# A change to a kernel

A Trainium2 kernel in Tile for eight cores. Each change is traced through the code before it is run; then its result is given, and at the end why.

## The inputs

From the reference program:

~~~python
kernel_name = 'mk_prb_d1_jaxref_r4_74323e'
~~~

The reference program's inputs, by name, type and shape, before any split over the cores:

~~~text
L0_attn_x: bfloat16 [4, 1024, 512]
L0_attn_Wq: bfloat16 [512, 512]
L0_attn_Wk: bfloat16 [512, 512]
L0_attn_Wv: bfloat16 [512, 512]
L0_attn_Wo: bfloat16 [512, 512]
L0_attn_rms_w: bfloat16 [512]
L0_ffn_W_syn: bfloat16 [2048, 512]
L0_ffn_b_syn: bfloat16 [2048]
L0_ffn_W_out: bfloat16 [512, 2048]
L0_ffn_b_out: bfloat16 [512]
L0_ffn_gamma: bfloat16 [512]
L0_ffn_beta: bfloat16 [512]
~~~

## The kernel

This version passes the check below. Parts that the changes do not touch are left out, as marked.

~~~python
import numpy as np
import ml_dtypes
from contextlib import ExitStack
from concourse import mybir, bass
from concourse.libnrt import (
    TRN2_NUM_CORES_PER_NODE as NODE,
    PhysicalAddress,
    get_dma_mask_from_physical,
    logical_to_physical_core_id,
)
from concourse.kernels.custom_comms.operand import DstId, remote_transfer
F32 = mybir.dt.float32
I32 = mybir.dt.int32
BF = mybir.dt.bfloat16
F16 = mybir.dt.float16
A = mybir.AluOpType
# ... lines 17 to 20 left out
P = 128
NT = 4
D = 512
N = 2048
KSEL = 204
CTR = 197.0
FACTORS = (1.0, 0.8, 0.5)
DENS = 359.0
WARM = 11
CFG = dict(
# ... lines 31 to 42 stand in the diff
    prep=[391.6, -374.4, 170.1, 19.8],
    state=[98.2],
    z=[504.0, 139.5, 135.0, -227.4],
    top=[51.6, 143.1, 7.3, 25.2],
    ffn=[280.1, 409.8, -49.6, -10.7],
    score=[24.1, 28.0, -48.2, -35.3],
    att=[-249.3, -72.6, -219.3, -438.5],
    resid=[311.7],
# ... lines 51 to 71 stand in the diff
    return {
        "L0_attn_x": (("core_a", "core_b"), "hbm", None),
        "L0_ffn_W_syn": (c8, None),
        "L0_ffn_W_out": (None, c8),
        "L0_ffn_b_syn": (c8,),
    }
def _tables():
    bf = ml_dtypes.bfloat16
    slopes = 2.0 ** (-0.5 * (np.arange(16) + 1.0))
    r = np.exp(-slopes)
# ... lines 82 to 86 left out
    dm = np.zeros((P, 4, 4, P))
# ... lines 88 to 90 left out
    for g in range(4):
        for b in range(4):
            h = b * 4 + g
            dm[:, g, b, :] = np.where(diff >= 0, r[h] ** np.maximum(diff, 0), 0.0)
# ... lines 95 to 98 left out
    return dict(
        rot=rot.astype(np.float32),
        f32t=f32t.astype(np.float32),
        bft=np.concatenate([qd.reshape(P, 512), dm.reshape(P, 2048)], axis=1).astype(bf),
        idm=np.eye(P).astype(np.float16),
        idb=np.eye(P).astype(bf),
    )
class Step:
    __slots__ = ("eng", "dur", "deps", "fn", "acq", "rel", "prio", "lat", "users", "level", "end", "at", "idx")
class Plan:
    LAT = 0.15
    def __init__(self):
        self.steps = []
    def op(self, eng, dur, deps, fn, acq=(), rel=(), prio=0.0, lat=None):
        s = Step()
        s.eng, s.dur, s.deps, s.fn, s.acq, s.rel, s.prio = eng, dur, list(deps), fn, list(acq), list(rel), prio
        s.lat = self.LAT if lat is None else lat
        s.users, s.level, s.end, s.at, s.idx = [], 0.0, None, None, len(self.steps)
        for d in s.deps:
            d.users.append(s)
        self.steps.append(s)
# ... lines 120 to 122 left out
        s.at, s.end = at, at
# ... lines 124 to 128 left out
def kernel(tc, ins, outs):
# ... lines 130 to 133 left out
    V, S, G, T = nc.vector, nc.scalar, nc.gpsimd, nc.tensor
    es = ExitStack()
    with es:
        sb = es.enter_context(tc.sbuf_pool(name="sb", bufs=1))
# ... lines 138 to 140 left out
        pmm = es.enter_context(tc.psum_pool(name="pmm", bufs=4))
# ... lines 142 to 144 left out
        es.enter_context(tc.manual_schedule(engines={ET.PE, ET.Activation, ET.DVE, ET.Pool, ET.SP}))
        def after(inst, dep):
            tc.add_manual_dep(inst.ins, dep.ins.name, mybir.DependencyInfo(mybir.DependencyClass.Sync, mybir.DependencyReason.DATA), reason="order")
        def flat(t):
            return t.rearrange("p a b -> p (a b)")
# ... lines 150 to 153 left out
        xt = sb.tile([P, NT, 512], BF, name="xt")
        xv = x[0].rearrange("(t p) d -> p t d", p=P)
        ws = early.tile([P, 2, 512], BF, name="ws")
        nc.sync.dma_start(out=ws[:], in_=ins["L0_ffn_W_syn"].rearrange("(a p) d -> p a d", p=P))
        S.dma_start(out=xt[:, 0:1, :], in_=xv[:, 0:1, :])
        idm = sb.tile([P, P], F16, name="idm")
        S.dma_start(out=idm[:], in_=tb["idm"][:, :])
        S.activation(warm[:], warm[:], AF.Sqrt)
        W = {nm: early.tile([P, 4, 512], BF, name="W" + nm) for nm in ("q", "k", "v")}
        def load_w(nm):
            return nc.sync.dma_start(out=W[nm][:], in_=ins["L0_attn_W" + nm].rearrange("(k p) n -> p k n", p=P))
        load_w("q")
        nc.sync.dma_start(out=xt[:, 1:2, :], in_=xv[:, 1:2, :])
        wo_ = early.tile([P, 4, 256], BF, name="wo_")
        bcol = sb.tile([P, 2], BF, name="bcol")
        with nc.allow_non_contiguous_dma(reason="small"):
            S.dma_start(out=bcol[:], in_=ins["L0_ffn_b_syn"].rearrange("(a p) -> p a", p=P))
        f32t = sb.tile([P, 161], F32, name="f32t")
# ... lines 172 to 179 stand in the diff
        G.memset(kvb[:], 0.0)
        wz = sb.tile([P, 512], BF, name="wz")
        V.memset(wz[:], 0.0)
        wps = pmm.tile([P, 512], F32, name="wps", tag="mm")
        for i in range(WARM):
            T.matmul(wps[:], lhsT=wz[:, 0:P], rhs=wz[:], start=True, stop=True)
        ms = sb.tile([P, 2], F32, name="ms")
        ms2 = sb.tile([P, 1], F32, name="ms2")
        mall = sb.tile([P, 8, 2], F32, name="mall")
        mall2 = sb.tile([P, 8, 1], F32, name="mall2")
# ... lines 190 to 193 left out
        def spread(cc, i, dst, src, acq):
            inc = cc.remote_dma_broadcast_einops(dst, src, remote_sem=cc.sems[i], repeat="R p f -> S p R f")
            cc.wait_inc(cc.sems[i], inc, acquire=[acq])
        phys_of = [[logical_to_physical_core_id(lg, k, trn_type="TRN2") for lg in range(NODE)] for k in range(2)]
        def to_rank0(cc, i, dst, src):
            n = NODE if phys_of[0] == phys_of[1] else 4 * NODE
            for arm in tc.SwitchCoreId([ET.Pool], n=n):
                rank = arm.logical % 8
                ps = arm.pa.phys
                pd = phys_of[arm.node_id_4 & 1][arm.logical - rank]
                pa = PhysicalAddress.from_phys(pd)
                mask = get_dma_mask_from_physical(ps, pd)
# ... lines 206 to 224 left out
        idb = sb.tile([P, P], BF, name="idb")
# ... lines 226 to 233 left out
        bft = sb.tile([P, 512 + 2048], BF, name="bft")
        qd = bft[:, 0:512]
        dm = bft[:, 512:2560].rearrange("p (a b) -> p a b", a=4)
        W["o"] = sb.tile([P, 4, 512], BF, name="Wo")
        rw = sb.tile([P, 4], BF, name="rw")
        rowb = {nm: sb.tile([P, 512], BF, name="row_" + nm) for nm in ("b_out", "beta", "gamma")}
        def late_loads(dep):
            after(load_w("v"), dep)
            nc.sync.dma_start(out=bft[:], in_=tb["bft"][:, :])
            for nm in ("b_out", "beta", "gamma"):
                nc.sync.dma_start(out=rowb[nm][:], in_=ins["L0_ffn_" + nm].rearrange("(o n) -> o n", o=1).broadcast_to([P, 512]))
# ... lines 245 to 249 left out
        plan = Plan()
        op, ext = plan.op, plan.ext
        PE, AC, DV, PO = "PE", "ACT", "DVE", "POOL"
# ... lines 253 to 255 left out
        B = {}
        def f():
            B["sum_i"] = V.tensor_reduce(ms[:, 0:1], ws[:, 0, :], axis=X, op=A.add, apply_absolute_value=True)
        o_s1 = op("DVE", 0.6, [e_ws], f, prio=1000)
        def f():
            junk = early.tile([P, 1024], BF, name="junk")
            B["junk"] = junk
            S.activation(junk[:, 0:512], ws[:, 1, :], AF.Abs, accum_out=ms[:, 1:2])
        o_s2 = op("ACT", 0.6, [e_ws], f, prio=1000)
        def f():
            spread(ca, 0, mall[:], ms[:], mall[:])
            mid_loads(B["sum_i"])
# ... lines 268 to 274 left out
        e_bft, e_row, e_wo = ext(20.0), ext(21.5), ext(23.0)
# ... lines 276 to 278 left out
        xn = sb.tile([P, NT, 512], F16, name="xn")
        nmr = sb.tile([P, NT], F32, name="nmr")
        xnT = sb.tile([P, 5, 512], F16, name="xnT")
# ... lines 282 to 287 left out
        qk = sb.tile([P, NT, 1024], BF, name="qk")
        v = sb.tile([P, NT, 512], BF, name="v")
# ... lines 290 to 295 left out
        qkT = sb.tile([P, NT, 8, P], BF, name="qkT")
        qdT = sb.tile([P, NT, 512], BF, name="qdT")
# ... lines 298 to 302 left out
        def f():
            V.tensor_reduce(msum[:, 0:1], mall[:].rearrange("p r f -> p (r f)"), axis=X, op=A.add)
        o_msum = op(DV, 0.1, [e_mall], f, prio=1000)
        def f():
            B["pS"] = psm.tile([P, 1], F32, name="pS", tag="sm")
            T.matmul(B["pS"][:], lhsT=ones32[:], rhs=msum[:, 0:1], start=True, stop=True)
# ... lines 309 to 320 left out
        def f():
            bound(0)
            scale(0)
        o_hp = op(DV, 0.15, [o_pS], f, rel=["sm"], prio=1000)
        q5 = sb.tile([P, 2, 2], F32, name="q5")
        def f():
            w5 = ws[:, :, 511:512].rearrange("p a o -> p (a o)")
            signs(G, q5[:, 0, :], q5[:, 1, :], w5, 0)
            G.tensor_tensor(q5[:, 0, :], q5[:, 0, :], q5[:, 1, :], op=A.subtract)
# ... lines 330 to 332 left out
        for a in range(2):
# ... lines 334 to 343 left out
            if a == 0:
                def f():
                    G.tensor_scalar(bq[:], bcol[:], rs[:], 0.0, op0=A.mult, op1=A.add)
                o_bq = op(PO, 0.3, [o_t], f, prio=995)
            def f(a=a):
                q = B["q", a]
                V.scalar_tensor_tensor(q[:], q[:], q5[:, 0, a:a + 1], B["neg", a][:], op0=A.subtract, op1=A.subtract)
            o_t = op(DV, 0.6, [o_t, o_q5], f, prio=990 - a)
            def f(a=a):
                V.tensor_copy(B["q", a][:, 511:512], bq[:, a:a + 1])
            o_t = op(DV, 0.1, [o_t, o_bq], f, prio=990 - a)
            def f(a=a):
                B["tw", a] = tr = ptr.tile([P, 4, P], F16, name="trw", tag="tr")
                for k in range(4):
                    T.transpose(tr[:, k, :], B["q", a][:, k * P:(k + 1) * P], idm[:])
            o_x = op(PE, 0.43, [o_t], f, acq=["tr"], prio=990)
            def f(a=a):
                B["mine_i", a] = (V.tensor_copy if a else S.copy)(mine[a][:], flat(B["tw", a][:]))
            o_x = op(DV if a else AC, 0.33 if a else 0.48, [o_x], f, rel=["tr"], prio=990)
            def f(a=a):
                spread(ca, 2 + a, evs[:, a].rearrange("p r b c -> p r (b c)"), mine[a][:], evs[:, a])
            o_b = op(PO, 0.1, [o_x], f, prio=990, lat=0.6)
            o_evs.append(op("NET", 2.95, [o_b], None, lat=1.0, prio=600))
            if a == 1:
                def f():
                    late_loads(B["mine_i", 1])
                op("SP", 0.1, [o_b], f)
                e_W["v"] = op("NET", 1.6, [o_b, o_evs[1]], None, prio=500, lat=0.95)
        def f():
            S.activation(B["junk"][:], flat(wo_[:]), AF.Abs, accum_out=ms2[:])
        o_s = op("ACT", 1.04, [e_w2], f, prio=CFG["tern1"][0])
        def f():
            spread(ca, 1, mall2[:], ms2[:], mall2[:])
        o_s = op(PO, 0.1, [o_s], f, prio=CFG["tern1"][0], lat=0.5)
        o_s = op("NET", 0.1, [o_s], None, lat=1.3)
        def f():
            V.tensor_reduce(msum[:, 1:2], mall2[:].rearrange("p r f -> p (r f)"), axis=X, op=A.add)
        o_s = op(DV, 0.1, [o_s], f, prio=CFG["tern1"][0])
        def f():
            B["pS"] = psm.tile([P, 1], F32, name="pS", tag="sm")
            T.matmul(B["pS"][:], lhsT=ones32[:], rhs=msum[:, 1:2], start=True, stop=True)
        o_s = op(PE, 0.1, [o_s], f, acq=["sm"], prio=CFG["tern1"][0])
        def f():
            bound(1)
            scale(1)
            V.tensor_tensor(so[:], sl[:], scl[:, 1:2], op=A.mult)
        o_s = op(DV, 0.35, [o_s, o_bq], f, rel=["sm"], prio=CFG["tern1"][0])
        E, eng = (PO, G) if CFG["tern_pool"] else (DV, V)
        neg2 = early.tile([P, 1024], F16, name="neg2")
        B["q", 2] = q2 = early.tile([P, 1024], F16, name="qt2")
        o_t = [o_s]
        for hh in range(2):
            def f(eng=eng, hh=hh):
                cc = slice(512 * hh, 512 * hh + 512)
                signs(eng, q2[:, cc], neg2[:, cc], flat(wo_[:])[:, cc], 1)
                eng.tensor_tensor(q2[:, cc], q2[:, cc], neg2[:, cc], op=A.subtract)
            o_t.append(op(E, 5.1 if E == PO else 0.9, [o_t[-1]], f, prio=CFG["tern1"][0]))
        o_t = o_t[-1]
        ev_i = []
        for hh in range(2):
            def f(hh=hh):
                q3 = B["q", 2][:].rearrange("p (a c) -> p a c", a=4)
                B["tw", 2, hh] = tr = ptr.tile([P, 4, P], F16, name="trw", tag="tr")
                for n in range(4):
                    T.transpose(tr[:, n, :], q3[:, n, hh * P:hh * P + P], idm[:])
            o_x = op(PE, 0.43, [o_t], f, acq=["tr"], prio=CFG["tern1"][0])
            def f(hh=hh):
                (S.copy if hh else V.tensor_copy)(mine[2][:, 512 * hh:512 * hh + 512], flat(B["tw", 2, hh][:]))
            ev_i.append(op(AC if hh else DV, 0.48 if hh else 0.33, [o_x], f, rel=["tr"], prio=CFG["tern1"][0]))
        def f():
            spread(ca, 4, evo[:].rearrange("p r a b -> p r (a b)"), mine[2][:], evo[:])
        o_b = op(PO, 0.1, ev_i, f, prio=CFG["tern1"][0], lat=0.6)
        o_evo = op("NET", 5.9, [o_b], None, lat=2.0)
        o_xT, o_proj, o_xp = [], [], []
        for t in range(NT):
            def f(t=t):
                V.bn_stats(st[:, t, :], xt[:, t, :])
                V.bn_aggr(mv[:, t, :], st[:, t, :])
            a1 = op(DV, 0.8, [e_x[t]], f)
            def f(t=t):
                S.activation(rstd[:, t:t + 1], mv[:, t:t + 1, 1], AF.Sqrt, bias=epsc[:])
            a2 = op(AC, 0.2, [a1], f)
            if t in CFG["xn_act"]:
                def f(t=t):
                    V.reciprocal(rstd[:, t:t + 1], rstd[:, t:t + 1])
                    V.scalar_tensor_tensor(nmr[:, t:t + 1], mv[:, t, 0:1], -1.0, rstd[:, t:t + 1], op0=A.mult, op1=A.mult)
                a3 = op(DV, 0.25, [a2], f)
                def f(t=t):
                    S.activation(xn[:, t, :], xt[:, t, :], AF.Identity, bias=nmr[:, t:t + 1], scale=rstd[:, t:t + 1])
                a3 = op(AC, 0.5, [a3], f)
            else:
                def f(t=t):
                    V.reciprocal(rstd[:, t:t + 1], rstd[:, t:t + 1])
                    V.tensor_scalar(xn[:, t, :], xt[:, t, :], mv[:, t, 0:1], rstd[:, t:t + 1], op0=A.subtract, op1=A.mult)
                a3 = op(DV, 0.55, [a2], f)
            def f(t=t):
                G.tensor_copy(xz[:, t, 0:127], xn[:, t, 384:511])
            a3b = op(PO, 0.3, [a3], f)
            def f(t=t):
                B["tx", t] = tr = ptr.tile([P, 5, P], F16, name="trx", tag="tr")
                for k in range(4):
                    T.transpose(tr[:, k, :], xn[:, t, k * P:(k + 1) * P], idm[:])
                T.transpose(tr[:, 4, :], xz[:, t, :], idm[:])
            a4 = op(PE, 0.4, [a3, a3b], f, acq=["tr"])
            o_xp.append(a4)
            def f(t=t):
                S.copy(xnT[:, :, t * P:(t + 1) * P], B["tx", t][:])
            a5 = op(AC, 0.6, [a4], f, rel=["tr"])
            o_xT.append(a5)
            pr = {}
            for nm in ("q", "k", "v"):
                def f(t=t, nm=nm):
                    B["pq", t, nm] = ps = pmm.tile([P, 512], F32, name="pq", tag="mm")
                    for k in range(4):
                        T.matmul(ps[:], lhsT=xnT[:, k, t * P:(t + 1) * P], rhs=W[nm][:, k, :], start=(k == 0), stop=(k == 3))
                m = op(PE, 1.06 if t else 1.3, [a5, e_W[nm]], f, acq=["mm"], prio=CFG["proj"][t])
                dve = [t, nm] in CFG["proj_dve"]
                def f(t=t, nm=nm, dve=dve):
                    dst = v[:, t, :] if nm == "v" else qk[:, t, (nm == "k") * 512:(nm == "k") * 512 + 512]
                    (V.tensor_copy if dve else S.copy)(dst, B["pq", t, nm][:])
                pr[nm] = op(DV if dve else AC, 0.6 if dve else 0.48, [m], f, rel=["mm"], prio=CFG["proj"][t])
            o_proj.append(pr)
        o_wop = None
        def f():
            G.tensor_copy(rwf[:], rw[:])
# ... lines 469 to 476 stand in the diff
            dve = t in CFG["rot_dve"]
            E, eng = (DV, V) if dve else (PO, G)
            def f(t=t, eng=eng, dve=dve):
                xq = qk[:, t, :].rearrange("p (g h j) -> p g h j", h=2, j=16)
                lo = xq[:, :, :, 0:8]
                rt = rot[:, t, 0:32].rearrange("p (c h j) -> p c h j", c=2, h=2)
                e = "v" if dve else "g"
                t1 = wk.tile([P, 32, 2, 8], F32, name="t1" + e, bufs=1)
                t2 = wk.tile([P, 32, 2, 8], F32, name="t2" + e, bufs=1)
                eng.tensor_tensor(t1[:], lo, rt[:, 0, :, :].unsqueeze(1).broadcast_to([P, 32, 2, 8]), op=A.mult)
                for h in range(2):
                    eng.tensor_tensor(t2[:, :, h, :], xq[:, :, 1 - h, 0:8], rt[:, 1, h, :].unsqueeze(1).broadcast_to([P, 32, 8]), op=A.mult)
                eng.tensor_tensor(lo, t1[:], t2[:], op=A.add)
            r1 = op(E, 2.0 if dve else 3.7, [o_proj[t]["q"], o_proj[t]["k"], e_rot], f, prio=CFG["prep"][t])
            def f(t=t, eng=eng):
                B["kdc", t] = kdc = wk.tile([P, 512], BF, name="kdc")
                eng.tensor_tensor(kdc[:].rearrange("p (h e) -> p h e", e=32), qk[:, t, 512:1024].rearrange("p (h e) -> p h e", e=32), kd.unsqueeze(2).broadcast_to([P, 16, 32]), op=A.mult)
            r2 = op(E, 0.62 if dve else 1.0, [r1], f, acq=["kdc"], prio=CFG["prep"][t])
            def f(t=t):
                B["tq", t] = tr = ptr.tile([P, 8, P], BF, name="trq", tag="tr")
                for a in range(8):
                    T.transpose(tr[:, a, :], qk[:, t, a * P:(a + 1) * P], idb[:])
            r3 = op(PE, 0.6, [r1], f, acq=["tr"], prio=CFG["prep"][t])
            def f(t=t):
                S.copy(qkT[:, t, :, :], B["tq", t][:])
            r4 = op(AC, 0.9, [r3], f, rel=["tr"], prio=CFG["prep"][t])
            o_qkT.append(r4)
            def f(t=t):
                V.tensor_tensor(qdT[:, t, :], flat(qkT[:, t, 0:4, :]), qd, op=A.mult)
            o_qd.append(op(DV, 0.34, [r4, e_bft], f, prio=CFG["prep"][t]))
            def f(t=t):
                B["pu", t] = pu = psm.tile([P, 4, 32], F32, name="pu", tag="sm")
                for b in range(4):
                    for g in range(4):
                        h = b * 4 + g
                        T.matmul(pu[32 * g:32 * g + 32, b, :], lhsT=B["kdc", t][:, 32 * h:32 * h + 32], rhs=v[:, t, 32 * h:32 * h + 32], start=True, stop=True, tile_position=(0, 32 * g))
            r5 = op(PE, 0.18, [r2, o_proj[t]["v"]], f, acq=["sm"], rel=["kdc"], prio=CFG["prep"][t])
            def f(t=t):
                S.copy(U[:, t, :], flat(B["pu", t][:]))
            o_U.append(op(AC, 0.16, [r5], f, rel=["sm"], prio=CFG["prep"][t]))
        prev = o_U[0]
        for t in range(1, NT):
            def f(t=t):
                p = U[:, 0, :] if t == 1 else Sl[:, (t - 1) % 2, :]
                d = Sl[:, t % 2, :]
                G.tensor_tensor(d, p, rc, op=A.mult)
                G.tensor_tensor(d, d, U[:, t, :], op=A.add)
            prev = op(PO, 0.93, [prev, o_U[t]], f, prio=CFG["state"][0])
# ... lines 525 to 528 left out
        o_late = op("SP", 0.01, [o_b] + [p[n] for p in o_proj for n in p], open_late)
        def f():
            coll_a.__exit__(None, None, None)
            B["Sall"] = Sall = B["late"].tile([P, 8, 128], F32, name="Sall", bufs=1)
            with tc.collective(replica_groups=G8, shared_outs=[Sall[:]], sems=1) as cc:
                spread(cc, 0, Sall[:], Sl[:, 1, :], Sall[:])
        o_sx = op(PO, 0.2, [prev, o_late, o_evo], f, prio=CFG["state"][0], lat=1.0)
        o_sall = op("NET", 1.5, [o_sx], None, lat=0.6)
        def f():
            V.tensor_scalar(Sin[:, 0, :], B["Sall"][:, bass.ds(slot, 1), :].rearrange("p a b -> p (a b)"), parc, None, op0=A.mult)
        o_sin = op(DV, 0.2, [o_sall], f, prio=CFG["state"][0])
        o_kvb = []
        for t in range(NT):
            if t:
                def f(t=t):
                    G.tensor_tensor(Sin[:, t, :], Sin[:, t - 1, :], rc, op=A.mult)
                    G.tensor_tensor(Sin[:, t, :], Sin[:, t, :], U[:, t - 1, :], op=A.add)
                o_sin = op(PO, 0.93, [o_sin], f, prio=CFG["state"][0])
            def f(t=t):
                for g in range(4):
                    G.tensor_copy(kvb[32 * g:32 * g + 32, t, :, 32 * g:32 * g + 32], Sin[32 * g:32 * g + 32, t, :].rearrange("p (b e) -> p b e", b=4))
            o_kvb.append(op(PO, 0.92, [o_sin], f, prio=CFG["state"][0]))
        ex = sb.tile([P, 8], F32, name="ex")
        exi = sb.tile([P, 1], mybir.dt.int16, name="exi")
        def exact_hidden(t):
# ... lines 554 to 557 left out
            for _ in range(15):
                G.tensor_tensor(cand, code, step, op=A.add)
# ... lines 560 to 562 left out
                for b in range(10, -1, -1):
                    G.tensor_tensor(junk[:, 0:1 << b], junk[:, 0:1 << b], junk[:, 1 << b:2 << b], op=A.add)
                G.tensor_copy(cnt, junk[:, 0:1])
                G.tensor_scalar(ge, cnt, KSEL - 0.5, step, op0=A.is_gt, op1=A.mult)
                G.tensor_tensor(code, code, ge, op=A.add)
                G.tensor_scalar(step, step, 0.5, None, op0=A.mult)
# ... lines 569 to 571 left out
            G.tensor_tensor(hd[t][:, 0:1024], hd[t][:, 0:1024], zs[t][:, 0:1024], op=A.mult)
            if t in CFG["hid_pool"]:
                G.tensor_copy(B["mg", t][:], hd[t][:, 1024:2048])
            else:
                G.tensor_tensor(hd[t][:, 1024:2048], hd[t][:, 1024:2048], zs[t][:, 1024:2048], op=A.mult)
        o_g, o_zall, o_used = [], [], list(o_qkT) + list(o_qd) + list(o_U)
        o_out = [None] * NT
        for t in range(NT):
            o_z = []
            for j in range(4):
                def f(t=t, j=j):
                    B["pz", t, j] = ps = pmm.tile([P, 512], F32, name="pz", tag="mm")
                    for k in range(4):
                        kx = 4 if k == 3 else k
                        T.matmul(ps[:], lhsT=xnT[:, kx, t * P:(t + 1) * P], rhs=evs[:, j // 2, 4 * (j % 2):4 * (j % 2) + 4, k, :], start=(k == 0), stop=(k == 3))
                m = op(PE, 1.06, [o_xT[t], o_evs[j // 2]], f, acq=["mm"], prio=CFG["z"][t])
                def f(t=t, j=j):
                    S.copy(zs[t][:, j * 512:(j + 1) * 512], B["pz", t, j][:])
                o_z.append(op(AC, 0.48, [m], f, rel=["mm"], prio=CFG["z"][t]))
            o_zall.extend(o_z)
            if t == 0:
# ... lines 593 to 595 left out
                def f():
                    s6 = sb.tile([P, 6], F32, name="s6")
                    V.bn_stats(s6[:], zs[0][:, 0:512])
                    B["m2"] = m2 = sb.tile([P, 2], F32, name="m2")
                    V.bn_aggr(m2[:], s6[:])
                c = op(DV, 0.8, [o_z[0]], f, prio=CFG["top"][0])
                def f():
                    B["pg"] = pg = psm.tile([P, 2], F32, name="pg", tag="sm")
                    T.matmul(pg[:], lhsT=ones32[:], rhs=B["m2"][:], start=True, stop=True)
                c = op(PE, 0.1, [c], f, acq=["sm"], prio=CFG["top"][0])
                def f():
                    S.activation(sg[:], B["pg"][:, 1:2], AF.Sqrt, scale=1.0 / P)
                c = op(AC, 0.2, [c], f, prio=CFG["top"][0])
                def f():
                    V.tensor_scalar(tc0[:], B["pg"][:, 0:1], 1.0 / P, None, op0=A.mult)
                    V.scalar_tensor_tensor(tc0[:], sg[:], 1.2816 + (KSEL - CTR) / DENS, tc0[:], op0=A.mult, op1=A.add)
                    for it, fa in enumerate(FACTORS):
                        for e in range(2):
                            V.tensor_scalar(gm[:, e, it:it + 1], sg[:], (1.0, -0.5)[e] * fa / DENS, None, op0=A.mult)
                o_guess = op(DV, 0.7, [c], f, rel=["sm"], prio=CFG["top"][0])
            def f(t=t):
                B["t", t] = tc0[:]
                B["arr", t] = wk.tile([P, 17], F32, name="arr", bufs=4)
            c = op("SP", 0.01, [o_guess], f)
            c_deps = [c] + o_z
            for it in range(len(FACTORS) + 1):
                last = it == len(FACTORS)
                dve = it in CFG["dve_counts"][t]
                def f(t=t, it=it, last=last, dve=dve):
                    acc = wk.tile([P, 1], F32, name=f"acc{it}", bufs=4)
                    B["acc", t] = acc
                    if dve:
                        o = wk.tile([P, N], F16, name="junkV", tag="junkV", bufs=1)
                        V.tensor_scalar(o[:], zs[t][:], B["t", t], None, op0=A.is_ge, op1=A.add, accum_out=acc[:])
                    else:
                        o = wk.tile([P, N], F16, name="sgn") if last else wk.tile([P, N], F16, name="junkA", bufs=1)
                        S.activation(o[:], zs[t][:], AF.Sign, bias=B["t", t], scale=-1.0, accum_out=acc[:])
                    if last:
                        B["sgn", t] = o
                cnt = op(DV if dve else AC, 1.2 if dve else 2.0, c_deps, f, acq=["sgn"] if last else [], prio=CFG["top"][t])
                if last:
                    break
                def f(t=t, it=it, dve=dve):
                    gb = wk.tile([P, 1], F32, name=f"gb{it}", bufs=4)
                    V.scalar_tensor_tensor(gb[:], sg[:], (-CTR if dve else N / 2 - CTR) * FACTORS[it] / DENS, B["t", t], op0=A.mult, op1=A.add)
                    B["gb", t] = gb
                g_ = op(DV, 0.08, c_deps[:1], f, prio=CFG["top"][t])
                def f(t=t, it=it, dve=dve):
                    end = it == len(FACTORS) - 1
                    tn = B["arr", t][:, 0:1] if end else wk.tile([P, 1], F32, name=f"tc{it + 1}", bufs=4)[:]
                    V.scalar_tensor_tensor(tn, B["acc", t][:], gm[:, 0 if dve else 1, it:it + 1], B["gb", t][:], op0=A.mult, op1=A.add)
# ... lines 647 to 650 left out
            def f(t=t):
                B["jj", t] = wk.tile([P, 1], F32, name="jj", bufs=4)
                V.tensor_scalar(B["jj", t][:], B["acc", t][:], 0.5, KSEL - N / 2, op0=A.mult, op1=A.add)
                V.tensor_tensor(B["sgn", t][:], B["sgn", t][:], zs[t][:], op=A.mult)
                B["c64", t] = wk.tile([P, 64], F32, name="c64", bufs=2)
            c = op(DV, 1.22, [cnt], f, prio=CFG["top"][t])
            for h in range(2):
                def f(t=t, h=h):
                    for s in range(4 * h, 4 * h + 4):
                        V.max(B["c64", t][:, 8 * s:8 * s + 8], B["sgn", t][:, 256 * s:256 * s + 256])
                c = op(DV, 1.34, [c], f, rel=["sgn"] if h else [], prio=CFG["top"][t])
            def f(t=t):
# ... lines 663 to 670 left out
                V.scalar_tensor_tensor(oh[:], iota, B["jj", t][:], arr[:], op0=A.is_equal, op1=A.mult, accum_out=vv[:])
# ... lines 672 to 676 left out
            def f(t=t):
                B["nbad", t] = nb = wk.tile([1, 1], F32, name="nbad", bufs=4)
                G.tensor_reduce(nb[:], B["bad", t][:], axis=mybir.AxisListType.C, op=A.add)
            c = op(PO, 0.25, [o_pick], f, prio=CFG["ffn"][t] + 20)
            o_flag = c
            mm_prev = None
            tevs = []
            hid, done = [o_flag], []
            for h in range(2):
                pool = h == 1 and t in CFG["hid_pool"]
                def f(t=t, h=h, pool=pool):
# ... lines 688 to 693 left out
                    if not pool:
                        V.tensor_tensor(hd[t][:, cc], m, zs[t][:, cc], op=A.mult)
                hid.append(op(DV, 0.45 if pool else 1.12, [o_pick, o_late], f, acq=["mg"] if pool else [], prio=CFG["ffn"][t]))
            def f(t=t):
                n = G.value_load(B["nbad", t][:].bitcast(I32), min_val=0, max_val=0x44800000)
                with tc.If(n > 0):
                    exact_hidden(t)
            o_if = op(PO, 1.2, hid, f, prio=CFG["ffn"][t] + 20)
            for h in range(2):
                c = o_if
                if h == 1 and t in CFG["hid_pool"]:
                    def f(t=t):
                        G.tensor_tensor(hd[t][:, 1024:2048], B["mg", t][:], zs[t][:, 1024:2048], op=A.mult)
                    c = op(PO, 2.25, [c], f, rel=["mg"], prio=CFG["ffn"][t])
                def f(t=t, h=h):
                    B["th", t, h] = tr = ptr.tile([P, 8, P], F16, name="trh", tag="tr")
                    for a in range(8):
                        T.transpose(tr[:, a, :], hd[t][:, (h * 8 + a) * P:(h * 8 + a + 1) * P], idm[:])
                x1 = op(PE, 0.58, [c], f, acq=["tr"], prio=CFG["ffn"][t])
                def f(t=t, h=h):
                    S.activation(hT[:, t % 2, h * 8:h * 8 + 8, :], B["th", t, h][:], AF.Copy, scale=so[:])
                x2 = op(AC, 1.0, [x1] + ([o_out[t - 2]] if t >= 2 else []), f, rel=["tr"], prio=CFG["ffn"][t])
                def f(t=t, h=h):
                    if h == 0:
                        B["po", t] = pmm.tile([P, 512], F32, name="po", tag="mm")
# ... lines 719 to 728 stand in the diff
                V.bn_stats(s6[:], B["po", t][:])
                B["fm2", t] = m2 = wk.tile([P, 2], F32, name="fm2", bufs=4)
                V.bn_aggr(m2[:], s6[:])
            c = op(DV, 0.8, [mm_prev], f, prio=CFG["ffn"][t])
            c_pre = c
            def f(t=t):
                B["fr", t] = r1 = wk.tile([P, 1], F32, name="fr1", bufs=4)
                S.activation(r1[:], B["fm2", t][:, 1:2], AF.Sqrt, bias=epsc[:])
            c = op(AC, 0.2, [c], f, prio=CFG["ffn"][t])
            E, eng = (PO, G) if t in CFG["fin_pool"] else (DV, V)
            def f(t=t, eng=eng):
                V.reciprocal(B["fr", t][:], B["fr", t][:])
                if eng is G:
                    B["nb", t] = nb = wk.tile([P, 1], F32, name="nb", bufs=4)
                    V.scalar_tensor_tensor(nb[:], B["fm2", t][:, 0:1], -1.0, B["fr", t][:], op0=A.mult, op1=A.mult)
            c_r = op(DV, 0.25 if E == PO else 0.08, [c], f, prio=CFG["ffn"][t])
            if E == PO:
                def f(t=t):
                    B["pre", t] = pre = wk.tile([P, 512], F32, name="pre")
                    S.activation(pre[:], B["po", t][:], AF.Identity, bias=B["nb", t][:], scale=B["fr", t][:])
                c_nrm = op(AC, 0.5, [c_r], f, rel=["mm"], acq=["pre"], prio=CFG["ffn"][t])
                def f(t=t):
                    G.tensor_tensor(B["pre", t][:], B["pre", t][:], rowb["gamma"][:], op=A.mult)
                c_nrm = op(PO, 1.1, [c_nrm], f, prio=CFG["ffn"][t])
            else:
                def f(t=t):
                    B["pre", t] = pre = wk.tile([P, 512], F32, name="pre")
                    V.scalar_tensor_tensor(pre[:], B["po", t][:], B["fm2", t][:, 0:1], rowb["gamma"][:], op0=A.subtract, op1=A.mult)
                c_nrm = op(DV, 0.66, [c_pre], f, rel=["mm"], acq=["pre"], prio=CFG["ffn"][t])
            sc = []
            for g in range(4):
                def f(t=t, g=g):
                    if g == 0:
# ... lines 762 to 768 stand in the diff
                    def f(t=t, g=g):
                        B["scb", t, g] = scb = wk.tile([P, 512], BF, name="scb")
# ... lines 771 to 781 stand in the diff
                for b in range(4):
                    T.matmul(pa[:, b, :], lhsT=kvb[:, t, b, :], rhs=qdT[:, t, b * P:(b + 1) * P], start=True, stop=False, skip_group_check=True)
                    for g in range(4):
                        h = b * 4 + g
                        T.matmul(pa[32 * g:32 * g + 32, b, :], lhsT=v[:, t, 32 * h:32 * h + 32], rhs=B["pm", t][:, g, b * P:(b + 1) * P], start=False, stop=True, tile_position=(0, 32 * g), skip_group_check=True)
            y = op(PE, 1.32, sc + [o_kvb[t], o_qd[t], o_proj[t]["v"]], f, acq=["pa"], prio=CFG["att"][t])
            def f(t=t):
                pf = flat(B["pa", t][:])
                B["attT", t] = attT = wk.tile([P, 512], BF, name="attT")
                S.copy(attT[:], pf)
                B["sq", t] = sq = wk.tile([P, 512], BF, name="sq")
                S.activation(sq[:], pf, AF.Square)
            y = op(AC, 0.96, [y], f, acq=["att"], rel=["pa"], prio=CFG["att"][t])
            def f(t=t):
                B["pss", t] = pss = psm.tile([P, 1], F32, name="pss", tag="sm")
                for b in range(4):
                    T.matmul(pss[:], lhsT=B["sq", t][:, b * P:(b + 1) * P], rhs=onec[:], start=(b == 0), stop=(b == 3))
                B["py", t] = ps = pmm.tile([P, 512], F32, name="py", tag="mm")
                for b in range(4):
                    T.matmul(ps[:], lhsT=B["attT", t][:, b * P:(b + 1) * P], rhs=Wop[:, b, :], start=(b == 0), stop=(b == 3))
            y = op(PE, 1.2, [y, o_wop], f, acq=["sm", "mm"], rel=["att"], prio=CFG["att"][t])
            def f(t=t):
                B["ar", t] = r1 = wk.tile([P, 1], F32, name="ar1", bufs=4)
                S.activation(r1[:], B["pss", t][:], AF.Sqrt, bias=epsc[:], scale=1.0 / 512.0)
            y2 = op(AC, 0.2, [y], f, rel=["sm"], prio=CFG["att"][t])
            if t in CFG["y_act"]:
                def f(t=t):
                    V.reciprocal(B["ar", t][:], B["ar", t][:])
                y = op(DV, 0.08, [y2], f, prio=CFG["att"][t])
                def f(t=t):
                    B["ya", t] = ya = wk.tile([P, 512], F32, name="ya", bufs=1)
                    S.activation(ya[:], B["py", t][:], AF.Copy, scale=B["ar", t][:])
                y = op(AC, 0.5, [y], f, acq=["ya"], rel=["mm"], prio=CFG["att"][t])
                def f(t=t):
                    G.tensor_tensor(xbe[:, t, :], B["ya", t][:], xbe[:, t, :], op=A.add)
                y = op(PO, 1.1, [y, o_xbb[t]], f, rel=["ya"], prio=CFG["att"][t])
            else:
                def f(t=t):
                    r1 = B["ar", t]
                    V.reciprocal(r1[:], r1[:])
                    V.scalar_tensor_tensor(xbe[:, t, :], B["py", t][:], r1[:], xbe[:, t, :], op0=A.mult, op1=A.add)
                y = op(DV, 0.85, [y, y2, o_xbb[t]], f, rel=["mm"], prio=CFG["att"][t])
            parts = [(0, 256), (256, 512)] if t == CFG["last"] else [(0, 512)]
            sums = []
            for c0, c1 in parts:
                def f(t=t, eng=eng, c0=c0, c1=c1):
                    d, a, b = fos[t][:, c0:c1], B["pre", t][:, c0:c1], xbe[:, t, c0:c1]
                    if eng is G:
                        G.tensor_tensor(d, a, b, op=A.add)
                    else:
                        V.scalar_tensor_tensor(d, a, B["fr", t][:], b, op0=A.mult, op1=A.add)
                n = len(parts)
                sums.append(op(E, (1.2 if E == PO else 0.64) / n + 0.04, [c_nrm, c_r, y] + sums, f, rel=["pre"] if c1 == 512 else [], prio=CFG["ffn"][t]))
                def f(t=t, c0=c0, c1=c1):
                    if "cg" not in B:
                        ev2 = evs[:].rearrange("p s a b c -> p (s a b c)").bitcast(BF).rearrange("p (t r d) -> p t r d", t=2, r=8)
                        B["gat"] = [
# ... lines 839 to 841 left out
                            qkT[:].rearrange("p t (a c) b -> p (t a) (c b)", a=2),
                        ]
                        B["gt"] = {}
                        B["cgm"] = tc.collective(replica_groups=G8, shared_outs=[evs[:], qk[:], qkT[:]], sems=NT + 1)
# ... lines 846 to 857 left out
                o_g.append(op(PO, 0.25, [sums[-1], o_sx], f, prio=CFG["ffn"][t], lat=0.3))
# ... lines 859 to 864 left out
~~~

## The check

Each version is built for the chip and then run in the instruction-level simulator with its race detector on. The run must end, and the outputs must be finite and agree with the reference within bounds. A version can fail by a data race, a semaphore race, a deadlock, NaN or inf, wrong values, a read of memory that it has not written, or a refusal by the build. The simulator fills memory that was never written with NaN and refuses most reads of bytes that still belong to an earlier tile. Tile gives a tile its slot at its first write; tiles of one tag take their slots in the order in which the code first writes them, while other ready work may be reordered; a deadlock over slots is found when the kernel is built. The race detector takes semaphore waits and drains, with what follows from them, as order. Queue order serves between TensorE's matmuls and transposes, except in the row-tile case below; on another engine it does not order a compute instruction's write after an earlier compute instruction's read, whatever the distance. It also counts as data races, when nothing orders them, two engines on one PSUM bank and 32-partition quadrant, reads included; two matmuls from different row tiles of one tiling mode into one bank and quadrant; and two Pool instructions in which different Q7 cores both read or both write the same 16 partitions, the cores being counted from each operand's start partition. A wait on an engine's compute instruction covers its earlier compute instructions. Most reads of SBUF or PSUM bytes last written under another tensor's name are refused, padding included.

## Change 1, to the kernel above

~~~diff
--- before.py
+++ after.py
@@ -31,12 +31,12 @@
     tern_pool=True,
     xn_act=[2, 3],
     y_act=[1],
-    last=2,
+    last=3,
     tern1=[895.4],
     hid_pool=[3, 2],
     fin_pool=[1],
     mask_pool=[[0, 2], [0, 3], [1, 0], [1, 2], [0, 0], [1, 3]],
-    dve_counts=[[1, 2], [0, 1], [0, 2], [2]],
+    dve_counts=[[1, 2], [1], [0, 2], [2]],
     rot_dve=[1],
     proj_dve=[[2, 'v'], [0, 'k'], [1, 'q'], [0, 'v']],
     proj=[325.8, 178.0, 279.3, 7.0],
@@ -51,21 +51,21 @@
 )
 ORDER = [
     4, 5, 50, 6, 7, 8, 51, 52, 15, 53, 62, 16, 54, 9, 17, 55, 19, 18, 10, 63, 56, 21, 20, 11,
-    22, 64, 23, 57, 27, 58, 65, 24, 28, 36, 25, 29, 59, 66, 26, 30, 67, 37, 74, 102, 68, 31, 75, 76,
-    87, 70, 77, 69, 38, 88, 71, 89, 90, 209, 110, 32, 91, 103, 104, 33, 34, 210, 147, 105, 78, 39, 111, 40,
-    149, 148, 41, 42, 155, 211, 150, 35, 156, 153, 157, 212, 106, 158, 151, 154, 339, 278, 217, 159, 280, 341, 161, 60,
-    219, 152, 160, 72, 43, 61, 107, 215, 108, 162, 73, 163, 115, 216, 79, 92, 80, 164, 165, 213, 167, 166, 116, 93,
-    272, 214, 168, 218, 133, 169, 44, 83, 117, 45, 220, 94, 222, 221, 109, 273, 84, 85, 223, 95, 101, 170, 224, 46,
-    81, 100, 225, 171, 335, 82, 226, 47, 172, 98, 227, 118, 276, 173, 112, 99, 336, 86, 96, 113, 228, 337, 277, 48,
-    97, 229, 119, 120, 338, 49, 136, 247, 126, 121, 188, 230, 123, 270, 124, 189, 248, 122, 333, 271, 231, 308, 334, 331,
-    234, 232, 134, 128, 332, 233, 190, 274, 129, 175, 235, 275, 196, 193, 197, 369, 130, 340, 249, 309, 239, 176, 236, 127,
-    252, 250, 370, 253, 174, 131, 177, 342, 132, 371, 344, 237, 251, 375, 372, 255, 135, 343, 178, 376, 310, 279, 137, 238,
-    198, 179, 311, 138, 125, 345, 347, 281, 256, 283, 346, 254, 240, 373, 191, 257, 194, 139, 192, 241, 282, 348, 195, 374,
-    114, 140, 181, 242, 349, 180, 141, 284, 286, 285, 142, 182, 350, 143, 243, 258, 287, 145, 244, 245, 351, 146, 183, 259,
-    246, 352, 288, 144, 199, 353, 314, 200, 356, 312, 354, 260, 313, 355, 377, 261, 262, 315, 357, 263, 201, 289, 378, 264,
-    358, 290, 202, 316, 265, 359, 291, 360, 266, 317, 361, 268, 269, 292, 294, 293, 362, 267, 318, 363, 295, 203, 296, 364,
-    319, 320, 300, 184, 297, 187, 185, 379, 186, 298, 204, 365, 205, 301, 380, 207, 208, 368, 299, 366, 302, 367, 381, 382,
-    206, 383, 303, 384, 385, 386, 304, 307, 305, 306, 321, 326, 322, 327, 324, 323, 329, 328, 330, 325,
+    22, 27, 23, 57, 28, 58, 24, 29, 36, 64, 25, 59, 30, 65, 26, 37, 66, 31, 103, 74, 67, 87, 68, 75,
+    76, 88, 70, 77, 89, 38, 69, 90, 71, 213, 39, 32, 91, 112, 104, 105, 34, 33, 214, 40, 151, 106, 78, 41,
+    153, 113, 152, 42, 159, 215, 154, 35, 160, 157, 161, 216, 107, 162, 155, 158, 282, 338, 163, 221, 284, 165, 340, 60,
+    223, 156, 164, 43, 72, 61, 108, 219, 109, 166, 73, 167, 117, 220, 79, 92, 80, 168, 169, 217, 171, 170, 93, 118,
+    276, 218, 172, 128, 173, 44, 85, 45, 120, 83, 86, 137, 277, 174, 222, 94, 101, 175, 334, 119, 95, 46, 110, 335,
+    224, 226, 81, 225, 47, 84, 48, 111, 280, 82, 227, 229, 49, 228, 176, 121, 98, 96, 177, 99, 281, 274, 230, 97,
+    231, 336, 140, 179, 122, 123, 180, 130, 192, 124, 126, 332, 232, 193, 275, 312, 125, 333, 330, 233, 127, 337, 278, 331,
+    138, 234, 339, 132, 131, 114, 235, 102, 135, 136, 279, 237, 236, 115, 139, 133, 251, 341, 141, 343, 313, 194, 342, 368,
+    134, 314, 238, 142, 100, 200, 315, 201, 344, 197, 346, 252, 143, 195, 369, 316, 239, 317, 370, 196, 374, 202, 375, 240,
+    243, 371, 241, 253, 372, 283, 318, 244, 242, 178, 181, 319, 198, 373, 199, 285, 287, 286, 345, 256, 245, 145, 347, 116,
+    146, 348, 288, 290, 289, 144, 182, 254, 129, 246, 203, 183, 349, 147, 257, 259, 260, 185, 258, 255, 184, 204, 291, 350,
+    261, 292, 149, 351, 262, 150, 247, 186, 248, 352, 205, 148, 249, 263, 250, 187, 355, 354, 206, 353, 293, 356, 376, 294,
+    360, 357, 377, 264, 295, 358, 320, 265, 266, 296, 267, 361, 321, 268, 359, 298, 362, 269, 299, 207, 270, 363, 297, 188,
+    272, 271, 300, 273, 191, 189, 304, 190, 208, 322, 364, 301, 365, 367, 323, 209, 305, 302, 366, 324, 211, 212, 378, 306,
+    303, 379, 380, 210, 381, 386, 382, 307, 387, 383, 384, 388, 385, 389, 390, 308, 311, 309, 310, 325, 326, 328, 327, 329,
 ]
 def input_shard_spec():
     c8 = ("core_a", "core_b", "hbm")
@@ -172,8 +172,6 @@
         kd, rc, iota = f32t[:, 0:16], f32t[:, 16:144], f32t[:, 144:161]
         ones32 = sb.tile([P, P], F32, name="ones32")
         V.memset(ones32[:], 1.0)
-        oner = sb.tile([P, P], BF, name="oner")
-        V.memset(oner[:], 1.0)
         onec = sb.tile([P, 1], BF, name="onec")
         V.memset(onec[:], 1.0)
         kvb = sb.tile([P, NT, 4, P], BF, name="kvb")
@@ -469,8 +467,11 @@
             for b in range(4):
                 G.tensor_scalar(Wop[:, b, :], W["o"][:, b, :], rwf[:, b:b + 1], 0.0, op0=A.mult, op1=A.add)
         o_wop = op(PO, 2.8, [e_wo], f)
-        o_xbb, o_qkT, o_qd, o_U = [], [], [], []
+        o_xnb, o_xbb, o_qkT, o_qd, o_U = [], [], [], [], []
         for t in range(NT):
+            def f(t=t):
+                G.tensor_tensor(xn[:, t, :], xn[:, t, :], rowb["b_out"][:], op=A.add)
+            o_xnb.append(op(PO, 1.1, [o_xp[t], e_row], f, prio=CFG["resid"][0]))
             def f(t=t):
                 G.tensor_tensor(xbe[:, t, :], xt[:, t, :], rowb["beta"][:], op=A.add)
             o_xbb.append(op(PO, 1.1, [e_x[t], e_row], f, prio=CFG["resid"][0]))
@@ -719,10 +720,8 @@
                     for a in range(8 * h, 8 * h + 8):
                         T.matmul(B["po", t][:], lhsT=hT[:, t % 2, a, :], rhs=evo[:, a % 8, a // 8, :], start=(a == 0), stop=(a == 15), skip_group_check=True)
                     if h == 0:
-                        T.matmul(B["po", t][:], lhsT=oner[0:1, :], rhs=rowb["b_out"][0:1, :], start=False, stop=False, skip_group_check=True)
-                        for k in range(4):
-                            T.matmul(B["po", t][:, k * P:(k + 1) * P], lhsT=xnT[:, k, t * P:(t + 1) * P], rhs=idm[:], start=False, stop=False, skip_group_check=True)
-                mm_prev = op(PE, 2.12 if h else 2.85, [x2, o_evo, o_s] + ([] if h else [e_row]) + ([mm_prev] if mm_prev else []), f, acq=["mm"] if h == 0 else [], prio=CFG["ffn"][t])
+                        T.matmul(B["po", t][:], lhsT=idm[:], rhs=xn[:, t, :], start=False, stop=False, skip_group_check=True)
+                mm_prev = op(PE, 2.12 if h else 2.4, [x2, o_evo, o_s] + ([] if h else [o_xnb[t]]) + ([mm_prev] if mm_prev else []), f, acq=["mm"] if h == 0 else [], prio=CFG["ffn"][t])
             o_out[t] = mm_prev
             def f(t=t):
                 s6 = wk.tile([P, 6], F32, name="f6", bufs=4)
@@ -762,7 +761,7 @@
                         B["pm", t] = B["late"].tile([P, 4, 512], BF, name=f"Pm{t}", bufs=1)
                     B["psc", t, g] = ps = pmm.tile([P, 4, P], F32, name="psc", tag="mm")
                     for b in range(4):
-                        T.matmul(ps[:, b, :], lhsT=qkT[32 * g:32 * g + 32, t, 4 + b, :], rhs=qkT[32 * g:32 * g + 32, t, b, :], start=True, stop=True, tile_position=(32 * g, 0))
+                        T.matmul(ps[:, b, :], lhsT=qkT[32 * b:32 * b + 32, t, 4 + g, :], rhs=qkT[32 * b:32 * b + 32, t, g, :], start=True, stop=True, tile_position=(32 * b, 0))
                 s1 = op(PE, 0.37, [o_qkT[t], o_late] + sc[:1], f, acq=["mm"], prio=CFG["score"][t])
                 o_used.append(s1)
                 if [t, g] in CFG["mask_pool"]:
@@ -771,11 +770,11 @@
                         S.copy(scb[:], flat(B["psc", t, g][:]))
                     s2 = op(AC, 0.48, [s1], f, acq=["scb"], rel=["mm"], prio=CFG["score"][t])
                     def f(t=t, g=g):
-                        G.tensor_tensor(B["pm", t][:, g, :], B["scb", t, g][:], dm[:, g, :], op=A.mult)
+                        G.tensor_tensor(B["pm", t][:, :, g * P:(g + 1) * P], B["scb", t, g][:].rearrange("p (b c) -> p b c", b=4), dm[:, :, g * P:(g + 1) * P], op=A.mult)
                     sc.append(op(PO, 1.1, [s2, e_bft], f, rel=["scb"], prio=CFG["score"][t]))
                 else:
                     def f(t=t, g=g):
-                        V.tensor_tensor(B["pm", t][:, g, :], flat(B["psc", t, g][:]), dm[:, g, :], op=A.mult)
+                        V.tensor_tensor(B["pm", t][:, :, g * P:(g + 1) * P], B["psc", t, g][:], dm[:, :, g * P:(g + 1) * P], op=A.mult)
                     sc.append(op(DV, 0.6, [s1, e_bft], f, rel=["mm"], prio=CFG["score"][t]))
             def f(t=t):
                 B["pa", t] = pa = pat.tile([P, 4, P], F32, name="pa")
~~~

### Trace

1. The diff, hunk by hunk.
 - CFG: `last` goes from 2 to 3, which moves the split of the final add. `dve_counts[1]` goes from `[0, 1]` to `[1]`, so one count moves from VectorE to ScalarE.
 - ORDER: a new issue order, highest index 390 where it was 386.
 - `oner` (SBUF, [128,128] BF) and its memset are removed.
 - New `o_xnb` steps: GpSimd adds `rowb["b_out"]` into `xn[:, t, :]` in place.
 - The `po` group (tag `mm`): five matmuls (one with `oner`, four with `xnT`) become one with `lhsT=idm[:]`, `rhs=xn[:, t, :]`.
 - Score matmuls: row tile `32 * g` becomes `32 * b`; `qkT` block indices swap; output is still `ps[:, b, :]`, tag `mm`.
 - Mask multiplies: `pm` and `dm` slices change from `[:, g, :]` to `[:, :, g*P:(g+1)*P]`.

2. `last` and `dve_counts`. The line `parts = [(0, 256), (256, 512)] if t == CFG["last"]` now splits t=3. Each part chains on `sums`, `rel=["pre"]` fires only at `c1 == 512`, and columns 0..511 are covered once. For t=1, it=0 takes the ScalarE branch: `acc` is the Sign sum, `gm` is picked with index 1, and `gb` uses `N / 2 - CTR`. All three choices follow the same `dve` flag, as they do for the iterations already on ScalarE. These close.

3. ORDER length. Does 390 match the steps? Each t adds one `o_xnb` op: 4 in total. The split adds the same ops for one t before and after, so nothing changes there. `dve_counts` changes the engine, not the number of ops. 386 + 4 = 390, so the numbering agrees.

4. `oner`. The only printed reader was the removed matmul, `lhsT=oner[0:1, :]`. `onec` keeps its own memset. No printed line still names `oner`.

5. `xn` in place. Could the add spoil a reader that needs the bare value? Readers of `xn[:, t, :]` are `G.tensor_copy(xz[:, t, 0:127], xn[:, t, 384:511])` and the four transposes `xn[:, t, k * P:(k + 1) * P]`. The new step depends on `o_xp[t]`, the transpose step, which depends on `a3b`, the xz copy. Tile also adds the WAR waits. `xnT` is copied out of PSUM, so the q/k/v and z products still see the bare value. On t=0 the order is xn write, xz copy, transposes, add, identity matmul; t=3 runs the same chain. `rowb["b_out"]` is loaded by `late_loads`, and `e_row` is a dep. Operands are all SBUF, legal on GpSimd.

6. The new `po` matmul. `idm.T @ xn` with K=128, M=128, N=512 gives `xn + b_out` across one 2 KiB bank. Before, the four chunks gave `xnT.T @ I = xn`, and the K=1 product gave the bias. The algebra is the same, with one F16 rounding of the sum added. It is issued after a=0..7, the first of which has `start=True`, so the bits are set and it accumulates. Both operands are F16. The dep `o_xnb[t]` replaces `e_row`. Closed.

7. Score indices. Is the head still paired with its decay mask? `qkT[:, t, a, :]` is the transpose of columns a*128.., so partitions 32b of block g hold head 4g+b. For g=1, b=2 that is head 6, and keys in block 4+1 are head 6 too. The table writes `h = b * 4 + g` at `dm[:, g, b, :]`, so head 6 sits at g'=2, b'=1. The new multiply takes `dm[:, :, 128:256]` at dim-1 index 2, which is that entry, and writes `pm[:, 2, 128:256]`. The att matmul for b'=1, g'=2 reads `pm[:, 2, 128:256]` with `v` columns 32*6. At g=0 (heads 0..3) and g=3 (heads 12..15) the same mapping holds. Values are right, shapes [128,4,128] agree on both branches, and the GpSimd branch reads `scb` in SBUF rather than PSUM.

8. Row tiles. `ps = pmm.tile([P, 4, P], F32, name="psc", tag="mm")` is 4*128*4 = 2048 bytes per partition: exactly one PSUM bank. Formerly, for g=2, all four matmuls used `tile_position=(64, 0)`, one row tile. Now for any g the loop issues:
 - b=0: row tile 0, output columns 0..127, partitions 0..127;
 - b=1: row tile 32, columns 128..255;
 - b=2: row tile 64, columns 256..383;
 - b=3: row tile 96, columns 384..511.
 All four write the same bank in all four quadrants.

9. Does anything order those four? They are issued inside one `f`, back to back on TensorE, with no instruction of another engine between them. `s1` is one Plan step, and its deps order only the group's beginning. The TensorE page of the Trainium skill says matmuls with different row groups run concurrently in the array, starts about 4 ns apart. The PSUM page adds that different row tiles must not access one bank at once, that software must synchronise them, and that measured pairs raised a collision or gave silently wrong sums. Disjoint columns do not help, because the conflict is by bank and quadrant. Tile serialises a same-bank pair of two engines, but two TensorE instructions get queue order only, and its table excludes row tiles from that safety. `pmm` gives a separate tile per g, while the conflicting writes share one tile. The suspicion stands.

10. Contrast with other tiled matmuls. `pu` and `pa` use `tile_position=(0, 32 * g)`: one row tile, different column tiles, so different quadrants. Those are untouched and are not this fault.

11. Weighing. The dataflow edits in steps 5 to 7 hold up numerically. Step 8's conflict arises in every psc group, 16 times per core, whatever the ORDER; it needs no rare schedule. The check counts two matmuls from different row tiles of one tiling mode into one bank and quadrant as a data race when nothing orders them. The forecast is a PSUM bank race, met at the first score group.

Verdict before the run: it fails with a data race (chance of passing: 4 in 100).

### Result

The version failed with a data race.

~~~text
concourse.bass_interp.WorkerRaceCondition: Worker process crashed during simulation: 1 (exit code 1), 2 (exit code 1), 3 (exit code 1), 4 (exit code 1), 5 (exit code 1), 6 (exit code 1), 7 (exit code 1), 8 (exit code 1)
Worker 1 raised bass_rust.PsumBankConflict: PSUM bank conflict (core 0): PE WRITE(psc_710) and the earlier PE WRITE(psc_710) both use PSUM bank 1, partitions 0-31, and nothing orders them: the earlier instruction is PE instruction #395 and engine PE is only synchronized with PE instructions through #353. PSUM collision: two Tensor Engine matmuls from different row tiles (stationary operands at SBUF partitions 0 and 32, tiling mode 32x128) write the same PSUM bank quadrant (partitions 0-127 and 0-127) without ordering. The PE array runs different row tiles of one tiling mode concurrently; on tr [cut]
Prior Instruction I-711 :  PE Matmult wait:S[Activation_88]>=41 out=[dt.float32@psc_710_set:[[512, 128], [1, 128]]] in=[dt.bfloat16@qkT_199_set:[[4096, 32], [1, 128]], dt.bfloat16@qkT_199_set+512:[[4096, 32], [1, 128]]] start_tensor_calc=True stop_tensor_calc=True tile_size=(32, 128) tile_position=(0, 0) ldweights=False  layer=timed_kernel
Current Instruction I-712 :  PE Matmult out=[dt.float32@psc_710_set+128:[[512, 128], [1, 128]]] in=[dt.bfloat16@qkT_199_set+131072:[[4096, 32], [1, 128]], dt.bfloat16@qkT_199_set+131584:[[4096, 32], [1, 128]]] start_tensor_calc=True stop_tensor_calc=True tile_size=(32, 128) tile_position=(32, 0) ldweights=False  layer=timed_kernel
Prior Instruction Traceback:
File "kernel.py", line 863, in kernel
plan.emit()
File "kernel.py", line 128, in emit
self.steps[i].fn()
File "kernel.py", line 764, in f
T.matmul(ps[:, b, :], lhsT=qkT[32 * b:32 * b + 32, t, 4 + g, :], rhs=qkT[32 * b:32 * b + 32, t, g, :], start=True, stop=True, t
~~~

## Trying a fix

Steps 8 and 9 found it: I-711 and I-712 are b=0 and b=1 of one score group, row tiles 0 and 32, both in psc_710, bank 1. A repair needs one row tile per `ps`, `32 * g`; both mask multiplies must then follow its heads `b * 4 + g`.

~~~diff
--- before.py
+++ after.py
@@ -762,5 +762,5 @@
                     B["psc", t, g] = ps = pmm.tile([P, 4, P], F32, name="psc", tag="mm")
                     for b in range(4):
-                        T.matmul(ps[:, b, :], lhsT=qkT[32 * b:32 * b + 32, t, 4 + g, :], rhs=qkT[32 * b:32 * b + 32, t, g, :], start=True, stop=True, tile_position=(32 * b, 0))
+                        T.matmul(ps[:, b, :], lhsT=qkT[32 * g:32 * g + 32, t, 4 + b, :], rhs=qkT[32 * g:32 * g + 32, t, b, :], start=True, stop=True, tile_position=(32 * g, 0))
                 s1 = op(PE, 0.37, [o_qkT[t], o_late] + sc[:1], f, acq=["mm"], prio=CFG["score"][t])
                 o_used.append(s1)
@@ -771,9 +771,9 @@
                     s2 = op(AC, 0.48, [s1], f, acq=["scb"], rel=["mm"], prio=CFG["score"][t])
                     def f(t=t, g=g):
-                        G.tensor_tensor(B["pm", t][:, :, g * P:(g + 1) * P], B["scb", t, g][:].rearrange("p (b c) -> p b c", b=4), dm[:, :, g * P:(g + 1) * P], op=A.mult)
+                        G.tensor_tensor(B["pm", t][:, g, :], B["scb", t, g][:], dm[:, g, :], op=A.mult)
                     sc.append(op(PO, 1.1, [s2, e_bft], f, rel=["scb"], prio=CFG["score"][t]))
                 else:
                     def f(t=t, g=g):
-                        V.tensor_tensor(B["pm", t][:, :, g * P:(g + 1) * P], B["psc", t, g][:], dm[:, :, g * P:(g + 1) * P], op=A.mult)
+                        V.tensor_tensor(B["pm", t][:, g, :], flat(B["psc", t, g][:]), dm[:, g, :], op=A.mult)
                     sc.append(op(DV, 0.6, [s1, e_bft], f, rel=["mm"], prio=CFG["score"][t]))
             def f(t=t):
~~~

Each `ps` is now written by four matmuls of one row tile, so queue order serves, and the next row tile goes to another tile's bank. Block b of group g is head `b * 4 + g`, which `dm[:, g, :]` and the attention product expect. The step count stays 390, with the same slots. The remaining risk is a fault that the early stop hid: the new `ORDER`, the in-place `xn` add or the identity matmul. Those traced clean, so a pass is likely. Chance of passing: 90 in 100.

The patched version passed the check.

The run confirms the patched version in the simulator, not on a chip. The patch cures the fault and adds no wait. It gives up the change's whole score hunk, four row tiles side by side in one step; the other hunks stay but were not tested alone. No other printed loop mixes row tiles. The forecast's "step count stays 390" is off: 390 is the highest index, and `s.idx` starts at 0. Its "A repair needs one row tile per `ps`" is too strong: a wait between the matmuls of different row tiles would also order them.

## Why change 1 failed

The deciding rule is in the PSUM page of the Trainium skill: matmuls of different row tiles must not access one bank at once, and software has to order them. Queue order does not serve there. Before the change, `32 * g` was constant in the loop over `b`, so each `ps` had one row tile.

A chip would be harmed: the PSUM page reports error 1004 at 4 or more fp32 columns per matmul, and these write 128.

The trace in hindsight. The forecast was right, and by the true cause. Steps 8 and 9 decided it.

Step 3 holds on recount: the highest index in `ORDER` goes from 386 to 390, and the four `o_xnb` ops account for the difference. The patched version keeps the in-place add of step 5 and the identity matmul of step 6, and it passes with them.

The new head mapping of step 7 was never run to an output: the failing version stopped early, and the patched version returns to the old mapping. Step 4 rested on printed readers only; some lines are left out.

To carry over. When a change moves `tile_position` rows from an outer loop to the inner one, check that matmuls of different row tiles of one tiling mode write different PSUM banks or different 32-partition quadrants, or that a wait or an explicit drain orders them; disjoint columns of one bank and quadrant do not separate them.
